# A change to a kernel

A Trainium2 kernel in raw Bass. Each change is traced through the code before it is run; then its result is given, and at the end why.

## The inputs

From the reference program:

~~~python
kernel_name = 'mk_metaformer_d2_conv_nchw512_r4_e0ccdc'
~~~

The reference program's inputs, by name, type and shape:

~~~text
x: float32 [16, 128, 24, 24]
L0_conv_codebook: float32 [1024]
L0_conv_bias: float32 [128]
L0_ffn_Wg: float32 [128, 8]
L0_ffn_W1: float32 [8, 128, 512]
L0_ffn_W2: float32 [8, 512, 128]
L1_conv_bias: float32 [128]
L1_conv_up_filter: float32 [12]
L1_conv_down_filter: float32 [12]
L1_ffn_router_w: float32 [128, 8]
L1_ffn_w1: float32 [8, 128, 256]
L1_ffn_w2: float32 [8, 256, 128]
L1_ffn_w3: float32 [8, 128, 256]
~~~

## The kernel

This version passes the check below. Parts that the changes do not touch are left out, as marked.

~~~python
from contextlib import ExitStack, contextmanager
import numpy as np
import concourse.bass as bass
from concourse import mybir
F32 = mybir.dt.float32
F32R = mybir.dt.float32r
BF16 = mybir.dt.bfloat16
I32 = mybir.dt.int32
U32 = mybir.dt.uint32
ALU = mybir.AluOpType
ACT = mybir.ActivationFunctionType
AX = mybir.AxisListType
P = 128
IMAGES, SIDE = 16, 24
PIXELS = SIDE * SIDE
TOKENS = IMAGES * PIXELS
TILES = TOKENS // P
# ... lines 18 to 25 stand in the diff
NORM_STEPS, PICK_STEPS, PLACE_STEPS = 3, 5, 4
CGS, CIN = 5, 26
CP = CGS * SIDE
# ... lines 29 to 34 left out
WRING, NRING = 4, 3
ROWS = 5
TPX = ROWS * SIDE
QT = 5
IG = 4
IMAGE_GROUPS = IMAGES // IG
GROUPS = IMAGE_GROUPS * QT
NC = IG * P
CHOICES = 2 * IG
ANSWERS = GROUPS * TPX * CHOICES
# ... lines 45 to 68 left out
def need(eng, sem, value, beat=None):
    if isinstance(value, int) and value <= 0:
        return
    eng.wait_ge(sem, value)
    if beat is not None:
        eng.sem_inc(beat, 1)
# ... lines 75 to 88 left out
class Chain:
    def __init__(self, eng, sem, base=0):
        self.eng, self.sem, self.base, self.n = eng, sem, base, 0
    def after(self, ins, beat=None):
        ins.then_inc(self.sem, 1)
        self.n += 1
        need(self.eng, self.sem, self.base + self.n, beat)
def conv0_phase(nc, io, r, xs, x):
    with ExitStack() as ctx:
        sb = lambda n, s, d=F32: ctx.enter_context(nc.sbuf_tensor(n, s, d))
        sem = ctx.enter_context(stage_semaphores(nc, ""))
# ... lines 100 to 111 left out
        x_in = [sem(f"c0_x_in{i}") for i in range(4)]
        w_in = [sem(f"c0_w_in{i}") for i in range(WRING)]
# ... lines 114 to 163 left out
            def high_w(i):
                act.wait_ge(w_in[i % WRING], 16 * (i // WRING + 1))
                if i >= 2:
                    act.wait_ge(acc_ready, i - 1)
                nc.scalar.activation(wh[0:CP, i % 2], wring[0:CP, i % WRING], ACT.Copy).then_inc(wh_ready, 1)
# ... lines 169 to 224 left out
        def _(dve):
# ... lines 226 to 241 left out
            def low_w(i):
                dve.wait_ge(wh_ready, i + 1)
                nc.vector.tensor_tensor(wl[0:CP, i % 2], wring[0:CP, i % WRING], wh[0:CP, i % 2].bitcast(F32), ALU.subtract
                                        ).then_inc(w_free, 1)
# ... lines 246 to 274 left out
            nc.vector.tensor_tensor(rstd[0:CP], rstd[0:CP], check[0:CP], ALU.mult).then_inc(rstd_ready, 1)
# ... lines 276 to 288 left out
class Routing:
    def __init__(self, nc, ctx):
        sb = lambda n, s, d=F32: ctx.enter_context(nc.sbuf_tensor(n, s, d))
        self.x = sb("x", [P, GROUPS, IG, CGS * CIN])
        self.ident = sb("ident", [P, P])
        self.before = sb("before", [P, P], BF16)
        self.ones = sb("ones", [P, P], BF16)
        self.blank = sb("blank", [P, EXPERTS, PAY])
# ... lines 297 to 299 left out
        self.dest = sb("dest", [P, GROUPS, CHOICES])
        self.wg = sb("wg", [P, 2, EXPERTS])
        self.table = sb("table", [1, 2, TABLE], I32)
        self.gh = sb("gh", [P, N_UP * PPX], F32R)
        self.gl = sb("gl", [P, N_UP * PPX], F32R)
        self.down = sb("down", [P, N_DOWN * TPX])
# ... lines 306 to 313 stand in the diff
    eng.dma_start(wt.w2[:].rearrange("p (e k) -> p e k", e=EXPERTS)[:, :, 0:k2 * P],
                  io[f"w2_{layer}"].rearrange("p e c d -> p e (c d)")).then_inc(w_in, 16)
class Norm:
    def __init__(self, nc, ctx, sem, name, eps, beat):
        sb = lambda n, s: ctx.enter_context(nc.sbuf_tensor(f"{name}_{n}", s, F32))
        self.nc, self.eps = nc, eps
        self.stats, self.mv = sb("stats", [P, IG, 6]), sb("mv", [P, IG, 2])
        self.rstd, self.shift = sb("rstd", [P, IG]), sb("shift", [P, IG])
        self.chain, self.beat = sem(f"{name}_chain"), beat
        self.var_ready, self.std_ready, self.shifted, self.applied = (sem(f"{name}_{n}") for n in ("var", "std", "shift", "applied"))
def norm_measure(m, dve, ig, q, x):
    nc, px, g = m.nc, pixels(q), QT * ig + q
    ch = Chain(dve, m.chain, NORM_STEPS * g)
    for t in range(IG):
        ins = nc.vector.bn_stats(m.stats[0:px, t, :], x[:, t, :])
    ch.after(ins, m.beat)
    for t in range(IG):
        ins = nc.vector.bn_aggr(m.mv[0:px, t, :], m.stats[0:px, t, :])
# ... lines 332 to 339 left out
    ch = Chain(dve, m.chain, NORM_STEPS * g + 2)
# ... lines 341 to 346 left out
def norm_apply_by_act(m, act, ig, q, out, x):
    px = pixels(q)
    need(act, m.shifted, QT * ig + q + 1, m.beat)
    for t in range(IG):
        ins = m.nc.scalar.activation(out[:, t, :], x[:, t, :], ACT.Identity, bias=m.shift[0:px, t:t + 1],
                                     scale=m.rstd[0:px, t:t + 1])
    ins.then_inc(m.applied, 1)
class Router:
    def __init__(self, nc, ctx, sem, r, layer, xs, beat):
        sb = lambda n, s, d=F32: ctx.enter_context(nc.sbuf_tensor(f"r{layer}_{n}", s, d))
        ps = lambda n: ctx.enter_context(nc.psum_tensor(f"r{layer}_ps_{n}", [P, 512], F32))
        self.nc, self.r, self.layer, self.xs = nc, r, layer, xs
# ... lines 359 to 362 left out
        self.gap, self.ex, self.den = sb("gap", [P, IG]), sb("ex", [P, IG]), sb("den", [P, IG])
        self.onehot, self.picked = sb("onehot", [P, IG, 2, EXPERTS]), sb("picked", [P, IG, EXPERTS], BF16)
        self.earlier = sb("earlier", [P, EXPERTS], BF16)
        self.group_sum = sb("group_sum", [P, EXPERTS])
        self.rank, self.prod = sb("rank", [P, IG * EXPERTS]), sb("prod", [P, IG, 2, EXPERTS])
        self.slot_f, self.slot = sb("slot_f", [P, CHOICES]), sb("slot", [P, QT, CHOICES], I32)
        self.count, self.tail_i = sb("count", [P, EXPERTS]), sb("tail_i", [1, EXPERTS], I32)
# ... lines 370 to 403 left out
        ins = ro.nc.tensor.transpose(ro.ps_t[:, t * P:t * P + px], ro.xn[0:px, q, 0, t, 0:P], ro.r.ident[0:px, 0:px])
# ... lines 405 to 416 left out
        ins = ro.nc.tensor.matmul(ro.ps_l[0:px, t * EXPERTS:(t + 1) * EXPERTS], ro.xnt[:, t, 0:px],
                                    ro.r.wg[:, ro.layer, :], start=True, stop=True)
# ... lines 419 to 421 left out
    ch = Chain(dve, ro.chain, (PICK_STEPS + PLACE_STEPS) * g)
    need(dve, ro.logits_ready, g + 1, ro.beat)
    cols = lambda t: ro.ps_l[0:px, t * EXPERTS:(t + 1) * EXPERTS]
    for t in range(IG):
        ins = nc.vector.max(ro.top[0:px, t, :], cols(t))
    ch.after(ins, ro.beat)
    for t in range(IG):
        ins = nc.vector.max_index(ro.top_at[0:px, t, :], ro.top[0:px, t, :], cols(t))
# ... lines 430 to 441 left out
def route_ranks(ro, pe, ig, q, tb=None):
# ... lines 443 to 456 left out
    ch = Chain(dve, ro.chain, (PICK_STEPS + PLACE_STEPS) * g + PICK_STEPS)
# ... lines 458 to 491 left out
        sb = lambda n, s, d=F32: ctx.enter_context(nc.sbuf_tensor(f"tables_{n}", s, d))
        self.nc, self.ro, self.r = nc, ro, r
        n, m = self.PART, self.TABLE_END
        self.part = (sb("wide", [1, n, EXPERTS], BF16), *(sb(k, [1, n])[:] for k in ("expert", "pack", "past", "past_e")))
        cut = lambda at, size: room[:, at:at + size]
# ... lines 497 to 499 left out
        self.n_i, self.n, self.upto = sb("n_i", [1, EXPERTS], I32), sb("n", [1, EXPERTS]), sb("upto", [1, EXPERTS])
        self.done = sb("done", [1, EXPERTS + 1])
# ... lines 502 to 505 left out
    ch = Chain(dve, tb.chain, tb.steps)
    return ch
def tables_prepare(tb, dve):
    no = tb.r.block_no[:, 0:EXPERTS]
# ... lines 510 to 513 left out
    tb.steps = 2
# ... lines 515 to 518 left out
    wide, expert, _, _, past_e = scratch
# ... lines 520 to 524 left out
    nc, (wide, _, _, past, past_e) = tb.nc, scratch
# ... lines 526 to 534 left out
    nc, (_, expert, pack, _, _) = tb.nc, scratch
# ... lines 536 to 543 left out
    nc, ro, ch = tb.nc, tb.ro, tables_chain(tb, dve)
# ... lines 545 to 561 left out
    tb.steps = ch.base + ch.n
def tables_rest(tb, dve, step):
    nc, ro, r, ch = tb.nc, tb.ro, tb.r, tables_chain(tb, dve)
    if step == 0:
        need(dve, ro.counted, 1)
        ch.after(nc.vector.tensor_copy(ro.count[0:1], ro.ps_rank[0:1, 0:EXPERTS]))
        nc.vector.tensor_tensor(ro.tail_i[:], ro.count[0:1], r.region[0:1, 0:EXPERTS], ALU.add).then_inc(ro.tail_ready, 1)
# ... lines 569 to 582 left out
    tb.steps = ch.base + ch.n
def route_store_tail(ro, sp, e):
    if e == 0:
        sp.wait_ge(ro.tail_ready, 1)
    end = sp.value_load(ro.tail_i[0:1, e:e + 1], min_val=0, max_val=EXPERTS * REGION - P)
# ... lines 588 to 597 stand in the diff
MOVED_BY_SP = tuple(g for g in range(GROUPS) if g not in MOVED_BY_ACT + MOVED_BY_POOL)
POOL_LANDING = 2
MOVED_BY_HARDWARE = sorted(MOVED_BY_ACT + MOVED_BY_SP)
def landing_of(g):
    slots, n, first = ((POOL_LANDING, MOVED_BY_POOL.index(g), LANDING - POOL_LANDING) if g in MOVED_BY_POOL
# ... lines 603 to 605 left out
def first_of(part):
    return PARTS[part - 1][1] if part else 0
def part_after(g):
    return next((k for k, (n, _) in enumerate(PARTS) if n == g + 1), None)
def batch_of_group(g):
    return next(k for k, (_, end) in enumerate(BATCHES) if g < end)
class FirstTables:
    def __init__(self, nc, ctx, sem, r):
        sb = lambda n, s, d=F32: ctx.enter_context(nc.sbuf_tensor(f"parts_{n}", s, d))
        self.nc, self.r = nc, r
        most = max(blocks - first_of(k) for k, (_, blocks) in enumerate(PARTS))
        self.n_i, self.tail_i = sb("n_i", [1, EXPERTS], I32), sb("tail_i", [1, EXPERTS], I32)
        self.n, self.left, self.less = sb("n", [1, EXPERTS]), sb("left", [1, EXPERTS]), sb("less", [1, EXPERTS])
        self.below, self.sums = sb("below", [1, EXPERTS, EXPERTS]), sb("sums", [1, EXPERTS, EXPERTS])
        self.upto, self.lim, self.taken = sb("upto", [1, EXPERTS]), sb("lim", [1, EXPERTS]), sb("taken", [1, EXPERTS])
        self.done = sb("done", [1, EXPERTS + 1])
        self.wide, self.expert, self.past = sb("wide", [1, most, EXPERTS]), sb("expert", [1, most]), sb("past", [1, most])
        self.chain_sem = sem("parts_chain")
        self.counted, self.count_read, self.ready, self.tail_ready = (
            sem("parts_" + n) for n in ("counted", "count_read", "ready", "tail_ready"))
def parts_prepare(tb, ch):
    no = tb.r.block_no[:, 0:EXPERTS]
# ... lines 628 to 630 left out
def parts_count(tb, dve, ch, k, counts):
    nc, last = tb.nc, k == len(PARTS) - 1
# ... lines 633 to 641 stand in the diff
    first = first_of(k)
    size = PARTS[k][1] - first
    wide, expert, past = tb.wide[:, 0:size], tb.expert[:, 0:size], tb.past[:, 0:size]
    spread = lambda v: v.unsqueeze(1).to_broadcast([1, size, EXPERTS])
# ... lines 646 to 650 left out
    elif step == 1:
# ... lines 652 to 654 left out
        ch.after(nc.vector.tensor_tensor(wide, wide, spread(tb.less[:]), ALU.mult))
    elif step == 2:
        nc.vector.tensor_scalar(r.table[:, 1, first:first + size], expert, float(EXPERTS - 1), float(FF), ALU.min, ALU.mult
# ... lines 658 to 665 stand in the diff
        nc.vector.tensor_tensor(tb.taken[:, 1:EXPERTS], tb.lim[:, 1:EXPERTS], tb.lim[:, 0:EXPERTS - 1], ALU.subtract)
        ch.after(nc.vector.tensor_copy(tb.taken[:, 0:1], tb.lim[:, 0:1]))
        need(dve, tb.ready, 2 * (k + 1))
        ch.after(nc.vector.tensor_tensor(tb.done[:, 0:EXPERTS], tb.done[:, 0:EXPERTS], tb.taken[:], ALU.add))
class FirstRouter:
    def __init__(self, nc, ctx, sem, r, xs, ps_t, ps_lr, ps_early):
        sb = lambda n, s, d=F32: ctx.enter_context(nc.sbuf_tensor(f"r0_{n}", s, d))
        self.nc, self.r, self.xs = nc, r, xs
# ... lines 674 to 678 left out
        self.gap, self.half = sb("gap", [P, IG]), sb("half", [P, IG])
        self.onehot, self.picked = sb("onehot", [P, IG, 2, EXPERTS]), sb("picked", [P, IG, EXPERTS], BF16)
        self.earlier, self.group_sum = sb("earlier", [P, EXPERTS], BF16), sb("group_sum", [P, EXPERTS])
        self.rank, self.prod = sb("rank", [P, IG * EXPERTS]), sb("prod", [P, IG, 2, EXPERTS])
        self.slot_f, self.slot = sb("slot_f", [P, CHOICES]), sb("slot", [P, QT, CHOICES], I32)
        self.scattered = [sem(f"scattered{q}") for q in range(QT)]
        self.landing = sb("landing", [P, LANDING, CGS, IG, CIN])
        self.x_in = [sem(f"x_in{s}") for s in range(LANDING)]
# ... lines 687 to 696 left out
    def counts(self):
# ... lines 698 to 704 left out
def first_move(ro, eng, c0_x, g):
    ig, q = divmod(g, QT)
    (slot, _, last), rows = landing_of(g), pixels(q) // SIDE
    if last is not None:
        eng.wait_ge(ro.x_copied, last + 1)
# ... lines 710 to 714 left out
    px, (slot, turn, _) = pixels(g % QT), landing_of(g)
# ... lines 716 to 725 left out
        ins = nc.vector.bn_stats(ro.stats[0:px, g % 2, t, :], ro.r.x[0:px, g, t, 0:P])
# ... lines 727 to 731 left out
        ins = nc.vector.bn_aggr(ro.mv[0:px, g, t, :], ro.stats[0:px, g % 2, t, :])
    ins.then_inc(ro.spread, 1)
def first_variance(ro, dve, k):
    begin, end = BATCHES[k]
# ... lines 736 to 739 left out
    begin, end = BATCHES[k]
# ... lines 741 to 743 left out
    begin, end = BATCHES[k]
# ... lines 745 to 755 left out
        ins = ro.nc.scalar.activation(ro.xn[0:px, q, 0, t, 0:P], ro.r.x[0:px, g, t, 0:P], ACT.Identity, bias=ro.shift[0:px, g, t:t + 1],
                                      scale=ro.rstd[0:px, g, t:t + 1])
# ... lines 758 to 763 left out
def first_turn(ro, pe, g):
    px, q = pixels(g % QT), g % QT
    need(pe, ro.applied, g + 1)
    need(pe, ro.xnt_ready, g)
    for t in range(IG):
        ins = ro.nc.tensor.transpose(ro.ps_t[:, t * P:t * P + px], ro.xn[0:px, q, 0, t, 0:P], ro.r.ident[0:px, 0:px])
    ins.then_inc(ro.turned, 1)
# ... lines 771 to 776 left out
def first_logits(ro, tb, pe, g):
    px = pixels(g % QT)
    need(pe, ro.xnt_ready, g + 1)
    need(pe, ro.picked_ready, g)
    if g >= BEFORE:
        need(pe, ro.slot_ready, g)
        need(pe, tb.count_read, sum(n <= g for n, _ in PARTS))
    for t in range(IG):
        ins = ro.nc.tensor.matmul(ro.logits(g)[:, t * EXPERTS:(t + 1) * EXPERTS], ro.xnt[:, t, 0:px], ro.r.wg[:, 0, :], start=True, stop=True)
    ins.then_inc(ro.logits_ready, 1)
def first_top(ro, dve, ch, g):
    nc, px = ro.nc, pixels(g % QT)
    need(dve, ro.logits_ready, g + 1)
    cols = lambda t: ro.logits(g)[:, t * EXPERTS:(t + 1) * EXPERTS]
    for t in range(IG):
        ins = nc.vector.max(ro.top[0:px, t, :], cols(t))
# ... lines 793 to 795 left out
        ins = nc.vector.max_index(ro.top_at[0:px, t, :], ro.top[0:px, t, :], cols(t))
# ... lines 797 to 804 left out
def first_half(ro, act, g):
    px = pixels(g % QT)
    need(act, ro.gap_ready, g + 1)
    ro.nc.scalar.activation(ro.half[0:px], ro.gap[0:px], ACT.Tanh, scale=-0.5).then_inc(ro.half_ready, 1)
def first_ranks(ro, pe, g):
    nc, px = ro.nc, pixels(g % QT)
    need(pe, ro.picked_ready, g + 1)
    out = lambda t: ro.ranks(g)[:, t * EXPERTS:IG * EXPERTS]
    nc.tensor.matmul(out(0), ro.r.before[0:px, 0:px], ro.picked[0:px].rearrange("p t e -> p (t e)"), start=True, stop=False)
    for t in range(IG - 1):
        nc.tensor.matmul(out(t + 1), ro.r.ones[0:px, 0:px],
                         ro.picked[0:px, t, :].unsqueeze(1).to_broadcast([px, IG - 1 - t, EXPERTS]), start=False, stop=False)
    nc.tensor.matmul(out(0), ro.r.ones[:, 0:px], ro.earlier[:].unsqueeze(1).to_broadcast([P, IG, EXPERTS]),
                     start=False, stop=True).then_inc(ro.rank_ready, 1)
def first_count(ro, tb, pe, k):
    need(pe, ro.slot_ready, PARTS[k][0])
    ro.nc.tensor.matmul(ro.counts(), ro.r.ones[:], ro.earlier[:], start=True, stop=True).then_inc(tb.counted, 1)
def first_place(ro, dve, ch, g):
# ... lines 823 to 833 left out
    nc.vector.tensor_copy(ro.slot[0:px, q], ro.slot_f[0:px]).then_inc(ro.slot_ready, 1)
def first_scatter(ro, pool, g, c):
# ... lines 836 to 838 left out
        need(pool, ro.slot_ready, g + 1)
    t, k = divmod(c, 2)
# ... lines 841 to 927 stand in the diff
        taken = [0]
# ... lines 929 to 947 stand in the diff
                for dst, name in ((fa, "up_a"), (fb, "up_b"), (r.down[:], "down_a"), (down_b, "down_b")):
                    sp.dma_start(dst, io[name].rearrange("p m k -> p (m k)")).then_inc(factors_in, 16)
# ... lines 950 to 954 left out
            def begin_part(k):
                sp.wait_ge(tb.ready, 2 * (k + 1))
# ... lines 957 to 964 stand in the diff
                    sp.wait_ge(tails, 16 * EXPERTS)
            for g in MOVED_BY_SP:
                first_move(ro, sp, c0_x, g)
                if g == MOVED_BY_SP[3]:
                    weights_load(wt, sp, io, 0, w_in)
            for s in range(LANDING):
# ... lines 971 to 986 stand in the diff
                first_copy_x(ro, act, n)
            for g in range(BEFORE + 1):
# ... lines 989 to 997 left out
                first_copy_rows(ro, act, g)
                first_copy_turned(ro, act, g)
# ... lines 1000 to 1029 stand in the diff
            for g in MOVED_BY_POOL:
                first_move(ro, pool, c0_x, g)
# ... lines 1032 to 1044 stand in the diff
            def weights(b):
                w[b] = pe.value_load(r.table[0:1, 1, b:b + 1], min_val=0, max_val=(EXPERTS - 1) * FF)
            for g in range(BEFORE + 1):
# ... lines 1048 to 1096 stand in the diff
            def table(k, step):
                if step == 0:
                    parts_count(tb, dve, tch, k, ro.counts()[0:1])
                else:
                    parts_step(tb, dve, tch, k, step - 1)
# ... lines 1102 to 1109 left out
            for g in range(BEFORE):
# ... lines 1111 to 1121 left out
                        first_variance(ro, dve, 2)
                elif g == 2:
                    first_scale(ro, dve, ch, 2)
# ... lines 1125 to 1159 stand in the diff
                elif s == FACTORS + 1:
                    nc.vector.tensor_tensor(r.down[:], r.down[:], down_b, ALU.mult)
                elif s == FACTORS + 2:
                    dve.wait_ge(gh_ready, 1)
                    nc.vector.tensor_tensor(r.gl[:], fa, r.gh[:].bitcast(F32), ALU.subtract)
class Experts:
    U, AHEAD = 8, 7
    STEPS = BLOCKS // U
    def __init__(self, nc, sem, r, wt, layer, xs, ys, sbuf, psum, beat, turn_b=None):
        self.nc, self.r, self.wt, self.layer, self.xs, self.ys, self.beat, self.turn_b = nc, r, wt, layer, xs, ys, beat, turn_b
        self.chunks = FF // P if layer == 0 else FF // P // 2
        self.hid = self.chunks * P
        self.xg, self.dest, self.weight, self.xh, self.xl, self.gate, self.h, self.ht, self.y = sbuf
        self.ps_x, self.ps_h, self.ps_ht, self.ps_y = psum
        self.x_in = [sem(f"x_in{s}") for s in range(self.U)]
        self.stored = [sem(f"stored{s}") for s in range(self.U)]
        (self.x_turned, self.x_split, self.h_ready, self.gated, self.hid_ready, self.h_turned, self.ht_ready, self.y_done,
         self.y_ready, self.hi_done) = (
            sem(n) for n in ("x_turned", "x_split", "h_ready", "gated", "hid_ready", "h_turned", "ht_ready", "y_done",
                             "y_ready", "hi_done"))
    def written_out(self, step, second_part=None):
        for it in range(self.STEPS):
# ... lines 1182 to 1198 left out
def experts_load(ex, sp, second_part=None, besides=None):
    U, AHEAD = ex.U, ex.AHEAD
# ... lines 1201 to 1216 left out
def experts_scatter(ex, pool):
    U = ex.U
# ... lines 1219 to 1369 left out
    def __init__(self, nc, ctx, sem, r, ys, ring, beat):
        self.nc, self.r, self.ring = nc, r, ring
        self.places = ys[0:ANSWERS].rearrange("(g p n) c -> p g (n c)", p=TPX, n=CHOICES)
        self.y = ctx.enter_context(nc.sbuf_tensor(f"answers_{ring}", [P, ring, IG, 2, P], F32))
        self.y_in = [sem(f"y_in{i}") for i in range(ring)]
        self.half, self.added, self.beat = sem("half"), sem("added"), beat
# ... lines 1376 to 1388 left out
def conv1_expert1_phase(nc, io, r, wt, xs, ys, kept):
    with ExitStack() as ctx:
# ... lines 1391 to 1396 left out
        BATCHES = (PAIRS + 1) // 2
# ... lines 1398 to 1413 left out
        MEASURE, ROOT, SCALE, HIGH, SPLIT = ([ROWS * q - n for q in range(QT)] for n in (8, 6, 5, 4, 3))
        DOWN = [last_pair(q) + LAG for q in range(QT)]
        after = lambda n: [s + n for s in DOWN]
        U = Experts.U
# ... lines 1418 to 1538 left out
            def room(what, s):
                if what == "x" and s == 0 or what == "ht":
                    pe.wait_ge(z_added, QT * ALL)
                elif what == "x":
                    pe.wait_ge(ro.xnt_ready, QT * ALL)
                elif what == "h":
                    pe.wait_ge(y_copied, PAIRS * ALL)
                    pe.wait_ge(w_low, EXPERTS)
                elif s % 2 == 0:
                    pe.wait_ge(ro.picked_ready, QT * ALL)
                else:
                    pe.wait_ge(ro.tail_ready, 1)
# ... lines 1551 to 1601 left out
        def _(dve):
# ... lines 1603 to 1633 left out
            def step(it, n):
# ... lines 1635 to 1655 left out
                if e is not None:
                    dve.wait_ge(w_high, e + 1)
                    cols = slice(e * FF, (e + 1) * FF)
# ... lines 1659 to 1665 left out
def combine_phase(nc, r, ys, out, kept):
    with ExitStack() as ctx:
        sem = ctx.enter_context(stage_semaphores(nc, "m_", kept))
        an = Answers(nc, ctx, sem, r, ys, QT, sem("beat"))
        stored = sem("stored")
        block = ctx.enter_context(nc.Block(no_gpsimd_drain=True))
        @block.sync
        def _(sp):
            groups(sp, lambda ig, q: answers_load(an, sp, ig, q))
        @block.vector
        def _(dve):
            groups(dve, lambda ig, q: answers_add(an, dve, nc.vector, ig, q))
        @block.scalar
        def _(act):
            def store(ig, q):
                need(act, an.added, QT * ig + q + 1)
                act.dma_start(tile_of(out, ig, q), r.x[0:pixels(q), bass.ds(QT * ig + q, 1), :, 0:P].rearrange("p a t c -> p (a t) c")
                              ).then_inc(stored, 16)
            groups(act, store)
            act.wait_ge(stored, 16 * GROUPS)
def host_layouts(a):
# ... lines 1687 to 1720 left out
    io["ident"] = np.eye(P, dtype=f32)
    io["before"] = (p[:, None] < p[None, :]).astype(f32)
    io["iota8"] = np.broadcast_to(np.arange(EXPERTS, dtype=f32), (P, IG, 2, EXPERTS)).reshape(P, CHOICES * EXPERTS)
# ... lines 1724 to 1733 stand in the diff
    pix = (np.arange(P) < TPX)[:, None]
    fa, fb = np.zeros((P, N_UP, PPX), f32), np.zeros((P, N_UP, PPX), f32)
# ... lines 1736 to 1752 left out
    io["down_a"], io["down_b"] = fa, fb
    io["bias1"] = np.ascontiguousarray(np.broadcast_to(np.asarray(a["L1_conv_bias"]), (1, IG, P))).reshape(1, NC)
# ... lines 1755 to 1761 stand in the diff
        with ExitStack() as inner:
            x = inner.enter_context(nc.sbuf_tensor("c0_x", [P, NW, CIN], F32))
            conv0_phase(nc, io, r, xs, x)
            wt = ExpertWeights(nc, inner, 0)
            route0_expert0_phase(nc, io, r, wt, xs, ys, x, kept)
        with ExitStack() as inner:
            wt = ExpertWeights(nc, inner, 1)
# ... lines 1769 to 1782 left out
~~~

## The check

Each version is built for the chip and then run in the instruction-level simulator with its race detector on. The run must end, and the outputs must be finite and agree with the reference within bounds. A version can fail by a data race, a semaphore race, a deadlock, NaN or inf, wrong values, a read of memory that it has not written, or a refusal by the build. The simulator fills memory that was never written with NaN and refuses most reads of bytes that still belong to an earlier tile. The race detector takes semaphore waits and drains, with what follows from them, as order. Queue order serves between TensorE's matmuls and transposes, except in the row-tile case below; on another engine it does not order a compute instruction's write after an earlier compute instruction's read, whatever the distance. It also counts as data races, when nothing orders them, two engines on one PSUM bank and 32-partition quadrant, reads included; two matmuls from different row tiles of one tiling mode into one bank and quadrant; and two Pool instructions in which different Q7 cores both read or both write the same 16 partitions, the cores being counted from each operand's start partition. A wait on an engine's compute instruction covers its earlier compute instructions. Most reads of SBUF or PSUM bytes last written under another tensor's name are refused, padding included.

## Change 1, to the kernel above

~~~diff
--- before.py
+++ after.py
@@ -18,8 +18,10 @@
 EXPERTS = 8
 FF = 512
 BLOCKS = 2 * TILES + EXPERTS
+PAIR = 2 * P
+FIRST_BLOCKS = (2 * TOKENS + EXPERTS * (PAIR - 1)) // PAIR
 TABLE = BLOCKS + 8
-REGION = TOKENS + P
+REGION = TOKENS + PAIR
 SPARE = TABLE - 2 * TILES
 PAY = 132
 DEST, WEIGHT = P, P + 1
@@ -306,8 +308,13 @@
 class ExpertWeights:
     def __init__(self, nc, ctx, layer):
         sb = lambda n, d=F32: ctx.enter_context(nc.sbuf_tensor(f"{n}_{layer}", [P, EXPERTS * FF], d))
-        self.w1h, self.w1l, self.w2 = sb("w1h", F32R), sb("w1l", F32R), sb("w2")
-        self.w1f = self.w1l[:].bitcast(F32)
+        self.w2 = sb("w2")
+        if layer == 0:
+            self.w1 = sb("w1")
+            self.w1f = self.w1[:]
+        else:
+            self.w1h, self.w1l = sb("w1h", F32R), sb("w1l", F32R)
+            self.w1f = self.w1l[:].bitcast(F32)
 def weights_load(wt, eng, io, layer, w_in):
     k2 = FF // P if layer == 0 else FF // P // 2
     eng.dma_start(wt.w1f, io[f"w1_{layer}"].rearrange("p e f -> p (e f)")).then_inc(w_in, 16)
@@ -588,10 +595,10 @@
     sp.dma_start(ro.xs[bass.ds(end, P), :], ro.r.blank[:, e, :]).then_inc(ro.tails, 16)
 def sure_blocks(groups_in):
     choices = 2 * IG * sum(pixels(g % QT) for g in range(groups_in))
-    return -(-(choices - EXPERTS * (P - 1)) // P)
+    return max(0, -(-(choices - EXPERTS * (PAIR - 1)) // PAIR))
 BEFORE = 6
 LANDING = 8
-PARTS = ((3, 15), (5, 29), (8, 50), (10, 65), (13, 86), (15, 101), (18, 123), (GROUPS, BLOCKS))
+PARTS = (*((n, sure_blocks(n)) for n in (4, 6, 8, 10, 12, 14, 16, 18)), (GROUPS, FIRST_BLOCKS))
 assert all(blocks <= sure_blocks(n) for n, blocks in PARTS[:-1])
 BATCHES = ((0, 1), (1, 5), (5, 9), (9, 14), (14, GROUPS))
 MOVED_BY_ACT, MOVED_BY_POOL = (1,), (4, 6, 8)
@@ -633,9 +640,9 @@
     need(dve, tb.counted, k + 1)
     if last:
         nc.vector.tensor_tensor(tb.tail_i[:], counts, tb.r.region[0:1, 0:EXPERTS], ALU.add).then_inc(tb.tail_ready, 1)
-    nc.vector.tensor_scalar(tb.n_i[:], counts, float(P - 1 if last else 0), None, ALU.add).then_inc(tb.count_read, 1)
+    nc.vector.tensor_scalar(tb.n_i[:], counts, float(PAIR - 1 if last else 0), None, ALU.add).then_inc(tb.count_read, 1)
     need(dve, tb.count_read, k + 1)
-    ch.after(nc.vector.tensor_scalar(tb.n_i[:], tb.n_i[:], 7, None, ALU.arith_shift_right))
+    ch.after(nc.vector.tensor_scalar(tb.n_i[:], tb.n_i[:], 8, None, ALU.arith_shift_right))
     ch.after(nc.vector.tensor_copy(tb.n[:], tb.n_i[:]))
 def parts_step(tb, dve, ch, k, step):
     nc, r = tb.nc, tb.r
@@ -658,8 +665,8 @@
                                 ).then_inc(tb.ready, 1)
         ch.after(nc.vector.tensor_reduce(past, wide, AX.X, ALU.add))
         ch.after(nc.vector.scalar_tensor_tensor(past, past, -1.0, r.block_no[:, 0:size], ALU.mult, ALU.add))
-        ch.after(nc.vector.scalar_tensor_tensor(past, expert, float(REGION // P), past, ALU.mult, ALU.add))
-        nc.vector.tensor_scalar(r.table[:, 0, first:first + size], past, tb.done[:, 0:1], float(P), ALU.add, ALU.mult
+        ch.after(nc.vector.scalar_tensor_tensor(past, expert, float(REGION // PAIR), past, ALU.mult, ALU.add))
+        nc.vector.tensor_scalar(r.table[:, 0, first:first + size], past, tb.done[:, 0:1], float(PAIR), ALU.add, ALU.mult
                                 ).then_inc(tb.ready, 1)
     elif k < len(PARTS) - 1:
         ch.after(nc.vector.tensor_scalar(tb.lim[:], tb.upto[:], float(size), None, ALU.min))
@@ -841,87 +848,93 @@
     ro.nc.gpsimd.indirect_dma_start(ro.xs, bass.IndirectOffsetOnAxis(ap=ro.slot[0:px, q, c:c + 1], axis=0),
                                     ro.xn[0:px, q, k, t, :], None).then_inc(ro.scattered[q], 16)
 class FirstExperts:
-    U, AHEAD = 8, 7
-    def __init__(self, nc, sem, r, wt, xs, ys, room, xhl, ps_xy, ps_h, ps_ht):
+    U, AHEAD, YU = 6, 5, 4
+    CHUNKS = FF // P
+    def __init__(self, nc, sem, r, wt, xs, ys, room, w1, ps_xy, ps_h):
+        self.w1 = w1
         self.nc, self.r, self.wt, self.xs, self.ys = nc, r, wt, xs, ys
-        self.xg = room(self.U * PAY).rearrange("p (u c) -> p u c", u=self.U)
-        self.dest, self.weight = room(self.U).bitcast(I32), room(self.U)
-        self.xh, self.xl = xhl
-        self.h, self.ht = (room(2 * FF).rearrange("p (i c) -> p i c", i=2) for _ in range(2))
-        self.y = room(self.U * P).rearrange("p (u c) -> p u c", u=self.U)
-        self.ps_xy, self.ps_h, self.ps_ht = ps_xy, ps_h, ps_ht
+        self.xg = room(self.U * 2 * PAY).rearrange("p (u i c) -> p u i c", u=self.U, i=2)
+        self.dest = room(self.U * 2).bitcast(I32).rearrange("p (u i) -> p u i", i=2)
+        self.xt = room(2 * PAIR).rearrange("p (b t) -> p b t", b=2)
+        self.ht = room(2 * self.CHUNKS * PAIR).rearrange("p (b c t) -> p b c t", b=2, c=self.CHUNKS)
+        self.y = room(self.YU * PAIR).rearrange("p (u i c) -> p u i c", u=self.YU, i=2)
+        self.ps_xy, self.ps_h = ps_xy, ps_h
         self.x_in = [sem(f"block_in{s}") for s in range(self.U)]
-        self.stored = [sem(f"stored{s}") for s in range(self.U)]
-        (self.x_turned, self.hi_done, self.x_split, self.h_ready, self.hid_ready, self.h_turned, self.ht_ready, self.y_done,
-         self.y_ready) = (sem(n) for n in ("x_turned", "hi_done", "x_split", "h_ready", "hid_ready", "h_turned", "ht_ready",
-                                           "y_done", "y_ready"))
+        self.stored = [sem(f"stored{s}") for s in range(self.YU)]
+        (self.x_turned, self.x_ready, self.w1_ready, self.h_ready, self.hid_ready, self.y_done, self.y_ready) = (
+            sem(n) for n in ("x_turned", "x_ready", "w1_ready", "h_ready", "hid_ready", "y_done", "y_ready"))
     def ps_x(self, b):
-        return self.ps_xy[b % 2][:, 0:P]
-    def ps_y(self, b):
-        return self.ps_xy[(b + 1) % 2][:, P:2 * P]
+        return self.ps_xy[b % 2][:, 0:PAIR]
+    def ps_y(self, b, i):
+        return self.ps_xy[b % 2][:, PAIR + i * P:PAIR + (i + 1) * P]
+    def ps_hid(self, b, c):
+        return self.ps_h[b % 2][c // 2][:, c % 2 * PAIR:(c % 2 + 1) * PAIR]
 def block_load(ex, sp, b):
     slot = b % ex.U
-    start = sp.value_load(ex.r.table[0:1, 0, b:b + 1], min_val=0, max_val=EXPERTS * REGION + (SPARE - 1) * P)
-    need(sp, ex.x_split, b - ex.U + 1)
-    sp.dma_start(ex.xg[:, slot, :], ex.xs[bass.ds(start, P), :]).then_inc(ex.x_in[slot], 16)
+    start = sp.value_load(ex.r.table[0:1, 0, b:b + 1], min_val=0, max_val=EXPERTS * REGION + SPARE * P - PAIR)
+    need(sp, ex.y_ready, 2 * (b - ex.U + 1))
+    sp.dma_start(ex.xg[:, slot], ex.xs[bass.ds(start, PAIR), :].rearrange("(i p) c -> p i c", p=P)).then_inc(ex.x_in[slot], 16)
 def block_turn_x(ex, pe, b):
     need(pe, ex.x_in[b % ex.U], 16 * (b // ex.U + 1))
-    need(pe, ex.y_ready, b - 4)
-    ex.nc.tensor.transpose(ex.ps_x(b), ex.xg[:, b % ex.U, 0:P], ex.r.ident[:]).then_inc(ex.x_turned, 1)
-def block_split(ex, dve, b):
+    need(pe, ex.y_ready, 2 * (b - 3))
+    for i in range(2):
+        ins = ex.nc.tensor.transpose(ex.ps_x(b)[:, i * P:(i + 1) * P], ex.xg[:, b % ex.U, i, 0:P], ex.r.ident[:])
+    ins.then_inc(ex.x_turned, 1)
+def block_copy_x(ex, dve, b):
     nc, i, slot = ex.nc, b % 2, b % ex.U
+    for n in range(max(0, b - ex.U), b - ex.U + 1):
+        need(dve, ex.stored[n % ex.YU], 32 * (n // ex.YU + 1))
     need(dve, ex.x_turned, b + 1)
-    need(dve, ex.h_ready, b - 1)
-    need(dve, ex.stored[slot], 16 * (b // ex.U))
-    nc.vector.tensor_copy(ex.xh[:, i, :], ex.ps_x(b)).then_inc(ex.hi_done, 1)
-    nc.vector.tensor_copy(ex.dest[:, slot:slot + 1], ex.xg[:, slot, DEST:DEST + 1])
-    nc.vector.tensor_copy(ex.weight[:, slot:slot + 1], ex.xg[:, slot, WEIGHT:WEIGHT + 1])
-    need(dve, ex.hi_done, b + 1)
-    nc.vector.tensor_tensor(ex.xl[:, i, :], ex.ps_x(b), ex.xh[:, i, :].bitcast(F32), ALU.subtract).then_inc(ex.x_split, 1)
-def block_first_product(ex, pe, b, w):
-    nc, wt, i = ex.nc, ex.wt, b % 2
-    need(pe, ex.x_split, b + 1)
-    need(pe, ex.hid_ready, b - 1)
-    nc.tensor.matmul(ex.ps_h[i][:], ex.xl[:, i, :], wt.w1h[:, bass.ds(w, FF)], start=True, stop=False)
-    nc.tensor.matmul(ex.ps_h[i][:], ex.xh[:, i, :], wt.w1l[:, bass.ds(w, FF)], start=False, stop=False)
-    nc.tensor.matmul(ex.ps_h[i][:], ex.xh[:, i, :], wt.w1h[:, bass.ds(w, FF)], start=False, stop=True).then_inc(ex.h_ready, 1)
+    need(dve, ex.h_ready, 2 * (b - 1))
+    nc.vector.tensor_copy(ex.dest[:, slot, :], ex.xg[:, slot, :, DEST])
+    nc.vector.tensor_copy(ex.xt[:, i, :], ex.ps_x(b)).then_inc(ex.x_ready, 1)
+def block_copy_w1(ex, dve, b):
+    w = dve.value_load(ex.r.table[0:1, 1, b:b + 1], min_val=0, max_val=(EXPERTS - 1) * FF)
+    need(dve, ex.h_ready, 2 * (b - 1))
+    ex.nc.vector.tensor_copy(ex.w1[:, b % 2, :], ex.wt.w1[:, bass.ds(w, FF)]).then_inc(ex.w1_ready, 1)
+def block_first_product(ex, pe, b):
+    nc, i = ex.nc, b % 2
+    need(pe, ex.x_ready, b + 1)
+    need(pe, ex.w1_ready, b + 1)
+    for c in range(ex.CHUNKS):
+        if c % 2 == 0:
+            need(pe, ex.hid_ready, 2 * (b - 2) + c // 2 + 1)
+        ins = nc.tensor.matmul(ex.ps_hid(b, c), ex.w1[:, i, c * P:(c + 1) * P], ex.xt[:, i, :], start=True, stop=True)
+        if c % 2:
+            ins.then_inc(ex.h_ready, 1)
 def block_activate(ex, act, b):
-    need(act, ex.h_ready, b + 1)
-    need(act, ex.h_turned, b - 1)
-    ex.nc.scalar.activation(ex.h[:, b % 2, :], ex.ps_h[b % 2][:], ACT.Silu).then_inc(ex.hid_ready, 1)
-def block_turn_h(ex, pe, b):
-    need(pe, ex.hid_ready, b + 1)
-    need(pe, ex.ht_ready, b - 1)
-    for c in range(FF // P):
-        ins = ex.nc.tensor.transpose(ex.ps_ht[b % 2][:, c * P:(c + 1) * P], ex.h[:, b % 2, c * P:(c + 1) * P], ex.r.ident[:])
-    ins.then_inc(ex.h_turned, 1)
-def block_copy_turned(ex, dve, b):
-    need(dve, ex.h_turned, b + 1)
-    need(dve, ex.y_done, b - 1)
-    ex.nc.vector.tensor_copy(ex.ht[:, b % 2, :], ex.ps_ht[b % 2][:]).then_inc(ex.ht_ready, 1)
+    for half in range(2):
+        need(act, ex.h_ready, 2 * b + half + 1)
+        need(act, ex.y_done, 2 * (b - 1))
+        ex.nc.scalar.activation(ex.ht[:, b % 2, 2 * half:2 * half + 2, :], ex.ps_h[b % 2][half][:].rearrange("p (c t) -> p c t", c=2),
+                                ACT.Silu).then_inc(ex.hid_ready, 1)
 def block_second_product(ex, pe, b, w):
-    need(pe, ex.ht_ready, b + 1)
-    need(pe, ex.x_split, min(b + 4, BLOCKS))
-    if b + 4 >= BLOCKS:
-        need(pe, ex.y_ready, b - 1)
-    for c in range(FF // P):
-        ins = ex.nc.tensor.matmul(ex.ps_y(b), ex.ht[:, b % 2, c * P:(c + 1) * P], ex.wt.w2[:, bass.ds(w + c * P, P)],
-                                  start=c == 0, stop=c == FF // P - 1)
-    ins.then_inc(ex.y_done, 1)
+    need(pe, ex.x_ready, min(b + 3, FIRST_BLOCKS))
+    need(pe, ex.y_ready, 2 * (b - 1))
+    for i in range(2):
+        for c in range(ex.CHUNKS):
+            if i == 0 and c % 2 == 0:
+                need(pe, ex.hid_ready, 2 * b + c // 2 + 1)
+            ins = ex.nc.tensor.matmul(ex.ps_y(b, i), ex.ht[:, b % 2, c, i * P:(i + 1) * P], ex.wt.w2[:, bass.ds(w + c * P, P)],
+                                      start=c == 0, stop=c == ex.CHUNKS - 1)
+        ins.then_inc(ex.y_done, 1)
 def block_answer(ex, act, b):
     slot = b % ex.U
-    need(act, ex.y_done, b + 1)
-    ex.nc.scalar.activation(ex.y[:, slot, :], ex.ps_y(b), ACT.Copy, scale=ex.weight[:, slot:slot + 1]).then_inc(ex.y_ready, 1)
-def block_scatter(ex, pool, b):
-    slot = b % ex.U
-    need(pool, ex.y_ready, b + 1)
-    ex.nc.gpsimd.indirect_dma_start(ex.ys, bass.IndirectOffsetOnAxis(ap=ex.dest[:, slot:slot + 1], axis=0), ex.y[:, slot, :], None
-                                    ).then_inc(ex.stored[slot], 16)
+    need(act, ex.stored[b % ex.YU], 32 * (b // ex.YU))
+    need(act, ex.y_done, 2 * b + 2)
+    for i in range(2):
+        ex.nc.scalar.activation(ex.y[:, b % ex.YU, i, :], ex.ps_y(b, i), ACT.Copy, scale=ex.xg[:, slot, i, WEIGHT:WEIGHT + 1]
+                                ).then_inc(ex.y_ready, 1)
+def block_scatter(ex, pool, b, i):
+    need(pool, ex.y_ready, 2 * b + i + 1)
+    ex.nc.gpsimd.indirect_dma_start(ex.ys, bass.IndirectOffsetOnAxis(ap=ex.dest[:, b % ex.U, i:i + 1], axis=0),
+                                    ex.y[:, b % ex.YU, i, :], None).then_inc(ex.stored[b % ex.YU], 16)
 def route0_expert0_phase(nc, io, r, wt, xs, ys, c0_x, kept):
     with ExitStack() as ctx:
         sem = ctx.enter_context(stage_semaphores(nc, "r0_", kept))
         bank = lambda n: ctx.enter_context(nc.psum_tensor(f"r0_ps_{n}", [P, 512], F32))
-        ps_xy, ps_h, ps_ht = ([bank(f"{n}{i}") for i in range(2)] for n in ("xy", "h", "ht"))
+        ps_xy = [bank(f"xy{i}") for i in range(2)]
+        ps_h = [[bank(f"h{i}{half}") for half in range(2)] for i in range(2)]
         ro = FirstRouter(nc, ctx, sem, r, xs, bank("t"), bank("lr"), ps_xy[0])
         tb = FirstTables(nc, ctx, sem, r)
         flat = c0_x[:].rearrange("p n c -> p (n c)")
@@ -929,19 +942,17 @@
         def room(cols):
             taken[0] += cols
             return flat[:, taken[0] - cols:taken[0]]
-        xhl = [ctx.enter_context(nc.sbuf_tensor(f"e0_{n}", [P, 2, P], F32R)) for n in ("xh", "xl")]
-        ex = FirstExperts(nc, sem, r, wt, xs, ys, room, xhl, ps_xy, ps_h, ps_ht)
+        ex = FirstExperts(nc, sem, r, wt, xs, ys, room, ctx.enter_context(nc.sbuf_tensor("e0_w1", [P, 2, FF], F32)), ps_xy, ps_h)
         fa, fb, down_b = room(N_UP * PPX), room(N_UP * PPX), room(N_DOWN * TPX)
-        w_in, w_high, w_low, tails, factors_in, g_ready, gh_ready = (
-            sem(n) for n in ("w_in", "w_high", "w_low", "tails", "factors_in", "g", "gh"))
+        w_in, tails, factors_in, g_ready, gh_ready = (
+            sem(n) for n in ("w_in", "tails", "factors_in", "g", "gh"))
         block = ctx.enter_context(nc.Block(no_gpsimd_drain=True))
-        PICK = {g: (15 * (g - BEFORE)) // 2 for g in range(BEFORE, GROUPS)}
+        PICK = {g: 7 * (g - BEFORE) for g in range(BEFORE, GROUPS)}
         AHEAD = ex.AHEAD
         MEASURE = {g: n * 5 // 2 for n, g in enumerate(range(BATCHES[2][1], GROUPS))}
         VARIANCE = {k: MEASURE[end - 1] + 2 for k, (_, end) in enumerate(BATCHES) if k > 2}
         FACTORS = PARTS[-2][1] - 4
         at = lambda steps, s, n=0: [g for g, first in steps.items() if first + n == s]
-        cols = lambda e: slice(e * FF, (e + 1) * FF)
         @block.sync
         def _(sp):
             def load_factors():
@@ -957,8 +968,8 @@
                 if k == len(PARTS) - 1:
                     sp.wait_ge(tb.tail_ready, 1)
                     for e in range(EXPERTS):
-                        end = sp.value_load(tb.tail_i[0:1, e:e + 1], min_val=0, max_val=EXPERTS * REGION - P)
-                        sp.dma_start(xs[bass.ds(end, P), :], r.blank[:, e, :]).then_inc(tails, 16)
+                        end = sp.value_load(tb.tail_i[0:1, e:e + 1], min_val=0, max_val=EXPERTS * REGION - PAIR)
+                        sp.dma_start(xs[bass.ds(end, PAIR), :], io["blank_pairs"][e]).then_inc(tails, 16)
                 for q in range(QT):
                     need(sp, ro.scattered[q], 16 * CHOICES * len(range(q, PARTS[k][0], QT)))
                 if k == len(PARTS) - 1:
@@ -971,16 +982,13 @@
                 sp.wait_ge(ro.x_in[s], 16 * CGS * sum(landing_of(g)[0] == s for g in range(GROUPS)))
             for b in range(AHEAD):
                 load(b)
-            for s in range(BLOCKS):
-                if s + AHEAD < BLOCKS:
+            for s in range(FIRST_BLOCKS):
+                if s + AHEAD < FIRST_BLOCKS:
                     load(s + AHEAD)
                 if s == PARTS[-3][1]:
                     load_factors()
         @block.scalar
         def _(act):
-            def high_w(e):
-                act.wait_ge(w_in, 32)
-                nc.scalar.activation(wt.w1h[:, cols(e)], wt.w1f[:, cols(e)], ACT.Copy).then_inc(w_high, 1)
             for g in MOVED_BY_ACT:
                 first_move(ro, act, c0_x, g)
             for n in range(2):
@@ -1000,30 +1008,27 @@
                 if 0 < g < BEFORE:
                     for n in range(3 * g + 2, 3 * g + 5):
                         first_copy_x(ro, act, n)
-                for e in range(EXPERTS):
-                    if 2 + e // 2 == g:
-                        high_w(e)
             block_activate(ex, act, 0)
-            block_activate(ex, act, 1)
-            for s in range(BLOCKS):
-                if s:
-                    block_answer(ex, act, s - 1)
-                if s + 2 < BLOCKS:
-                    block_activate(ex, act, s + 2)
-                for k in at(VARIANCE, s, 1):
+            def route(v):
+                for k in at(VARIANCE, v, 1):
                     first_root(ro, act, k)
-                for g in at(PICK, s, 2):
+                for g in at(PICK, v, 2):
                     first_half(ro, act, g)
-                for g in at(PICK, s, -3):
+                for g in at(PICK, v, -3):
                     first_copy_turned(ro, act, g)
-                for g in at(PICK, s, -4):
+                for g in at(PICK, v, -4):
                     first_copy_rows(ro, act, g)
-                for g in at(PICK, s, -5):
+                for g in at(PICK, v, -5):
                     first_normalise(ro, act, g)
+            for s in range(FIRST_BLOCKS):
+                if s + 1 < FIRST_BLOCKS:
+                    block_activate(ex, act, s + 1)
+                route(2 * s)
+                block_answer(ex, act, s)
+                route(2 * s + 1)
                 if s == FACTORS + 1:
                     act.wait_ge(g_ready, 1)
                     nc.scalar.activation(r.gh[:], fa, ACT.Copy).then_inc(gh_ready, 1)
-            block_answer(ex, act, BLOCKS - 1)
         @block.gpsimd
         def _(pool):
             first_clear(ro, pool)
@@ -1032,13 +1037,13 @@
             for g in range(BEFORE):
                 for c in range(CHOICES):
                     first_scatter(ro, pool, g, c)
-            for b in range(BLOCKS):
-                block_scatter(ex, pool, b)
+            for v in range(2 * FIRST_BLOCKS):
+                block_scatter(ex, pool, v // 2, v % 2)
                 for n in range(CHOICES):
-                    for g in at(PICK, b, 1 + n - n // 4):
+                    for g in at(PICK, v, 1 + n - n // 4):
                         first_scatter(ro, pool, g, n)
-            for s in range(ex.U):
-                pool.wait_ge(ex.stored[s], 16 * (BLOCKS // ex.U))
+            for s in range(ex.YU):
+                pool.wait_ge(ex.stored[s], 32 * len(range(s, FIRST_BLOCKS, ex.YU)))
         @block.tensor
         def _(pe):
             w = {}
@@ -1048,49 +1053,45 @@
                 if g:
                     first_ranks(ro, pe, g - 1)
                 first_turn(ro, pe, g)
+                if g == BEFORE and part_after(g - 1) is not None:
+                    first_count(ro, tb, pe, part_after(g - 1))
                 first_logits(ro, tb, pe, g)
-                if g and part_after(g - 1) is not None:
+                if 0 < g < BEFORE and part_after(g - 1) is not None:
                     first_count(ro, tb, pe, part_after(g - 1))
+            def route(v):
+                for g in at(PICK, v, 2):
+                    first_ranks(ro, pe, g)
+                for g in at(PICK, v, 4):
+                    if part_after(g) is not None:
+                        first_count(ro, tb, pe, part_after(g))
+                for g in at(PICK, v, -2):
+                    if g > BEFORE:
+                        first_logits(ro, tb, pe, g)
+                for g in at(PICK, v, -4):
+                    first_turn(ro, pe, g)
             pe.wait_ge(tb.ready, 2)
-            for b in range(3):
+            for b in range(2):
                 weights(b)
             for b in range(2):
                 block_turn_x(ex, pe, b)
-            pe.wait_ge(w_low, EXPERTS)
-            for b in range(2):
-                block_first_product(ex, pe, b, w[b])
-            block_turn_x(ex, pe, 2)
-            for s in range(BLOCKS):
-                block_turn_h(ex, pe, s)
-                if s + 3 < BLOCKS:
-                    block_turn_x(ex, pe, s + 3)
-                if s:
-                    block_second_product(ex, pe, s - 1, w[s - 1])
-                if s + 2 < BLOCKS:
-                    block_first_product(ex, pe, s + 2, w[s + 2])
-                if s + 3 < BLOCKS:
+            pe.wait_ge(w_in, 32)
+            block_first_product(ex, pe, 0)
+            for s in range(FIRST_BLOCKS):
+                if s + 2 < FIRST_BLOCKS:
+                    block_turn_x(ex, pe, s + 2)
+                if s + 1 < FIRST_BLOCKS:
+                    block_first_product(ex, pe, s + 1)
+                route(2 * s)
+                if s + 2 < FIRST_BLOCKS:
                     for k in range(1, len(PARTS)):
-                        if s + 3 == first_of(k):
+                        if s + 2 == first_of(k):
                             pe.wait_ge(tb.ready, 2 * (k + 1))
-                    weights(s + 3)
-                for g in at(PICK, s, 2):
-                    first_ranks(ro, pe, g)
-                for g in at(PICK, s, 4):
-                    if part_after(g) is not None:
-                        first_count(ro, tb, pe, part_after(g))
-                for g in at(PICK, s, -2):
-                    if g > BEFORE:
-                        first_logits(ro, tb, pe, g)
-                for g in at(PICK, s, -4):
-                    first_turn(ro, pe, g)
-            block_second_product(ex, pe, BLOCKS - 1, w[BLOCKS - 1])
+                    weights(s + 2)
+                block_second_product(ex, pe, s, w[s])
+                route(2 * s + 1)
         @block.vector
         def _(dve):
             ch, tch = Chain(dve, ro.chain_sem), Chain(dve, tb.chain_sem)
-            def low_w(e):
-                dve.wait_ge(w_high, e + 1)
-                nc.vector.tensor_tensor(wt.w1l[:, cols(e)], wt.w1f[:, cols(e)], wt.w1h[:, cols(e)].bitcast(F32), ALU.subtract
-                                        ).then_inc(w_low, 1)
             def pick(g):
                 first_top(ro, dve, ch, g)
                 first_pick(ro, dve, ch, g)
@@ -1125,35 +1126,41 @@
                 elif g == 3:
                     for n in range(4):
                         table(0, 1 + n)
-                for e in range(EXPERTS):
-                    if 2 + e // 2 == g:
-                        low_w(e)
-            for b in range(3):
-                block_split(ex, dve, b)
-            for s in range(BLOCKS):
-                block_copy_turned(ex, dve, s)
-                if s + 3 < BLOCKS:
-                    block_split(ex, dve, s + 3)
-                if s < 4:
-                    table(1, 1 + s)
-                for g in at(PICK, s, 0):
+            def route(v):
+                if v < 4:
+                    table(1, 1 + v)
+                for g in at(PICK, v, 0):
                     first_top(ro, dve, ch, g)
-                for g in at(PICK, s, 1):
+                for g in at(PICK, v, 1):
                     first_pick(ro, dve, ch, g)
-                for g in at(PICK, s, 3):
+                for g in at(PICK, v, 3):
                     first_place(ro, dve, ch, g)
                 for n in range(5):
-                    for g in at(PICK, s, 4 + n):
+                    for g in at(PICK, v, 4 + n):
                         if part_after(g) is not None:
                             table(part_after(g), n)
-                for g in at(MEASURE, s, 0):
+                for g in at(MEASURE, v, 0):
                     first_measure(ro, dve, g)
-                for g in at(MEASURE, s, 1):
+                for g in at(MEASURE, v, 1):
                     first_spread(ro, dve, g)
-                for k in at(VARIANCE, s, 0):
+                for k in at(VARIANCE, v, 0):
                     first_variance(ro, dve, k)
-                for k in at(VARIANCE, s, 2):
+                for k in at(VARIANCE, v, 2):
                     first_scale(ro, dve, ch, k)
+            dve.wait_ge(tb.ready, 2)
+            dve.wait_ge(w_in, 32)
+            for b in range(2):
+                block_copy_w1(ex, dve, b)
+                block_copy_x(ex, dve, b)
+            for s in range(FIRST_BLOCKS):
+                if s + 2 < FIRST_BLOCKS:
+                    for k in range(1, len(PARTS)):
+                        if s + 2 == first_of(k):
+                            dve.wait_ge(tb.ready, 2 * (k + 1))
+                    block_copy_w1(ex, dve, s + 2)
+                    block_copy_x(ex, dve, s + 2)
+                route(2 * s)
+                route(2 * s + 1)
                 if s == FACTORS:
                     dve.wait_ge(factors_in, 64)
                     nc.vector.scalar_tensor_tensor(fa, fa, 4.0, fb, ALU.mult, ALU.mult).then_inc(g_ready, 1)
@@ -1724,10 +1731,11 @@
     io["region"] = np.broadcast_to(np.arange(EXPERTS, dtype=f32) * REGION, (P, IG, EXPERTS)).reshape(P, IG * EXPERTS)
     io["block_no"] = np.arange(TABLE, dtype=f32).reshape(1, TABLE)
     io["dest"] = (np.arange(GROUPS)[:, None] * TPX * CHOICES + p[:, None, None] * CHOICES + np.arange(CHOICES)).astype(f32)
-    blank = np.zeros((EXPERTS + SPARE, P, PAY), f32)
-    blank[:, :, DEST] = ANSWERS + np.arange((EXPERTS + SPARE) * P).reshape(EXPERTS + SPARE, P)
+    blank = np.zeros((2 * EXPERTS + SPARE, P, PAY), f32)
+    blank[:, :, DEST] = ANSWERS + np.arange((2 * EXPERTS + SPARE) * P).reshape(2 * EXPERTS + SPARE, P)
     io["blank"] = blank[:EXPERTS].transpose(1, 0, 2).reshape(P, EXPERTS * PAY)
-    io["blank_rows"] = blank[EXPERTS:].reshape(SPARE * P, PAY)
+    io["blank_pairs"] = blank[:2 * EXPERTS].reshape(EXPERTS, PAIR, PAY)
+    io["blank_rows"] = blank[2 * EXPERTS:].reshape(SPARE * P, PAY)
     fu, fd = np.asarray(a["L1_conv_up_filter"]), np.asarray(a["L1_conv_down_filter"])
     h, w = np.arange(P) // SIDE, np.arange(P) % SIDE
     e, j = np.arange(PPX) // UP, np.arange(PPX) % UP
@@ -1755,7 +1763,7 @@
     return {k: np.ascontiguousarray(v) for k, v in io.items()}
 def metaformer(nc, io, out):
     dram = lambda n, rows, cols: nc.dram_tensor(n, (rows, cols), F32).ap()
-    xs, ys = dram("routed", EXPERTS * REGION + SPARE * P, PAY), dram("answers", ANSWERS + (EXPERTS + SPARE) * P, P)
+    xs, ys = dram("routed", EXPERTS * REGION + SPARE * P, PAY), dram("answers", ANSWERS + (2 * EXPERTS + SPARE) * P, P)
     kept = []
     with ExitStack() as ctx:
         r = Routing(nc, ctx)
~~~

### Trace

1. Hunks, in order.
- Constants: PAIR = 256, FIRST_BLOCKS, REGION = TOKENS + 256.
- Layer 0 `w1` becomes one F32 tensor in place of `w1h` and `w1l`.
- `sure_blocks` and `PARTS` are in pairs.
- `parts_count` rounds by 255 and shifts by 8; `parts_step` uses REGION // PAIR and PAIR.
- `FirstExperts` and the `block_*` functions: six xg slots, four y slots, the hidden activations produced already transposed, `ps_h` as four banks, no `ps_ht`.
- Phase set-up: new `e0_w1`, `PICK` = 7 per group in half-steps.
- SP: 256-row tails from `blank_pairs`. Act, Pool, PE and DVE loops: rewritten over 79 blocks.
- Host `blank` arrays and the size of `ys` grow.

2. Constants. TOKENS = 9216 and TILES = 72, so BLOCKS = 152, TABLE = 160, SPARE = 16. FIRST_BLOCKS = 20472 // 256 = 79. REGION = 9472 = 37·256 = 74·128, exact for both layers. Groups hold 120 pixels, and 96 when q = 4. `sure_blocks` for 4, 6, ..., 18 gives 8, 14, 22, 29, 36, 44, 50, 58. Each is the ceiling of (choices − 2040)/256, a lower bound on the sum of floors. The last part covers 58..78.

3. Do the spare blocks fit? The true total lies between 72 and 79, so at most 7 blocks are unused. They need 7·256 = 1792 rows, and the spare area has 16·128 = 2048. The bound `EXPERTS * REGION + SPARE * P - PAIR` admits them. A tail starts at most at 7·REGION + 9216 = 8·REGION − 256, equal to the new max. Dummy destinations: the pairs use 0..2047 past ANSWERS and the blank rows 2048..4095; `ys` has 32·128 = 4096. All fit without overlap.

4. PSUM banks. xy 2 + h 4 + t + lr = 8, the full set. Space: w1 saves 16 KiB a partition, `e0_w1` takes 4 KiB and xh/xl returned 2 KiB. Rooms in c0_x now total 1584 + 12 + 512 + 2048 + 1024 = 5180 columns, against 1056 + 16 + 2048 + 1024 = 4144 before. NW, N_UP and PPX are not printed, so the fit with fa, fb and down_b cannot be formed.

5. xy bank, block b. x uses columns 0:256 and y 256:512 of bank b % 2. `block_turn_x(b)` runs at s = b−2, before `block_second_product(b-2)`, so the last y there is b−4. `need(pe, ex.y_ready, 2 * (b - 3))` covers it. DVE's read of x(b−2) ended before first product b−2, by `x_ready` ≥ b−1. Does y(b) collide with DVE reading x(b+2)? `need(pe, ex.x_ready, min(b + 3, FIRST_BLOCKS))` stops that. Act's read of y(b−2) is covered by `y_ready` ≥ 2(b−1). Act reads y only after `y_done` ≥ 2b+2, when both halves are written.

6. Accumulation. y(b,0) finishes its four matmuls before y(b,1) starts with a flag that clears the bank's bits; the Trainium skill's PSUM page makes that harmful only for an open group. In `ps_hid` every matmul is start and stop. Before chunks 0 and 2, PE waits `hid_ready` ≥ 2(b−2)+1 and +2, so Act has left each half bank.

7. SBUF reuse.
- xt and `e0_w1` slot b % 2: `h_ready` ≥ 2(b−1) means first product b−2 is done.
- ht: `y_done` ≥ 2(b−1) before Act writes.
- xg slot b % 6: SP waits `y_ready` ≥ 2(b−5), so Act's scale reads of block b−6 are over, and through y_done and x_ready PE's and DVE's reads as well.
- dest, b = 6: the loop gives n = 0 and waits stored[0] ≥ 32; b = 5 gives an empty range, rightly. b = 78: n = 72, stored[0] ≥ 608.
- y: stored[b % 4] ≥ 32·(b//4), block b−4 landed.

Two scatters share one stored semaphore. The DMA page warns that a partial value tells nothing, but every wait asks for both at the full 32, and the next pair is issued only after that. The final waits are 32·20 for slots 0..2 and 32·19 for slot 3.

8. New operands. `ex.w1[:, i, c·128:]` is [128,128] F32, the moving xt is [128,256] F32, and the output is 256 columns in one bank. The product is W1ᵀx = hᵀ, which `ht[:, b%2, c, i·128:]` then feeds as stationary. The Silu input is rearranged to [128,2,256], matching the output. `e0_w1` is written by DVE before PE reads it, through `w1_ready`. DVE's copy waits `w_in` 32, and PE's w2 use follows its own `w_in` 32. The removed high/low passes took only waits that these replace.

9. Table timing in the prologue. Part 0 now ends at group 4 and part 1 at group 6 = BEFORE. PE issues count 0 at g = 4, after logits 4. Count 1 is issued at g = 6 before `first_logits(6)`, which needs `count_read` ≥ 2; the opposite order would hang, and the moved line avoids it. DVE's `elif g == 3` runs steps 1..4 of part 0. The call `table(0, 0)` lies in left-out lines. Step 0 needs slot_ready 4, hence place(3) first; a form keyed on `part_after(g)` fits, but it cannot be confirmed here.

10. Steady state. PICK[7] = 7: count and table step 0 at v = 11, logits 8 at v = 12 needs count_read 3, in order. Part 2 is ready at v = 14, and DVE first waits for it at s = 12. Part 5: table v 53..57, needed at s = 34. Part 8: PICK[19] = 91, table v 95..99 (s ≤ 49), needed at s = 56. Its last scatter is at v = 98, Pool block 49, before load 58 is needed at PE s = 56. No part waits for its own blocks.

11. Cycles. PE at s: turn s+2, first s+1, second s. Second(s) needs DVE copy s+2, which needs first product s (done at s−1) and stored s−4. Act's activate(s+1) needs second(s−1). Pool at block s−4 reaches only groups with PICK+1 ≤ 2s−7, whose place at PICK+3 precedes DVE step s. No cycle.

12. Statistics and factors. MEASURE ends at 25; VARIANCE is 12 and 27; scales at 14 and 29; normalise 9 at 16 and 14 at 51. Factors load at SP s = 50 and are used at 54..56, under 79. PE, SP and DVE read table cells only after `tb.ready`.

13. Weighing: no printed line gives a fault. The open places are the c0_x room and the unseen `table(0, 0)` call. The riskiest new access is PE's y write in the bank DVE reads for x(b+2), closed by `need(pe, ex.x_ready, min(b + 3, FIRST_BLOCKS))`. The forecast is a pass.

Verdict before the run: it passes the check (chance of passing: 77 in 100).

### Result

The version passed the check. It also gave the right result on a Trainium2 chip.

## Why change 1 passed

A near version failed with a data race:

~~~text
RaceCondition: Single-core race (core 0)
WRITE(answers) without proper synchronization with prior op WRITE(answers) that updates r0_stored3 to 464, but this WRITE only waited on r0_stored3 >= 448. Both are SDMA packets (numbered per (queue, engine) ring, over the whole run, in the order their producers registered them): prior is packet #293 on SWDGE queue 0 (qPoolDynamic) engine 15; current is packet #294 on SWDGE queue 0 (qPoolDynamic) engine 15: same ring (engine 15), but no packet from #293 up to (not including) #294 carries DMB or WB, and a bit on the later packet itself orders nothing before it. Remedy: DMB or WB on the earlier  [cut]
[cut]
~~~

From that version to this one:

~~~diff
--- before.py
+++ after.py
@@ -970,10 +970,9 @@
                     for e in range(EXPERTS):
                         end = sp.value_load(tb.tail_i[0:1, e:e + 1], min_val=0, max_val=EXPERTS * REGION - PAIR)
-                        for half in range(2):
-                            sp.dma_start(xs[bass.ds(end + half * P, P), :], r.blank[:, e, :]).then_inc(tails, 16)
+                        sp.dma_start(xs[bass.ds(end, PAIR), :], io["blank_pairs"][e]).then_inc(tails, 16)
                 for q in range(QT):
                     need(sp, ro.scattered[q], 16 * CHOICES * len(range(q, PARTS[k][0], QT)))
                 if k == len(PARTS) - 1:
-                    sp.wait_ge(tails, 32 * EXPERTS)
+                    sp.wait_ge(tails, 16 * EXPERTS)
             for g in MOVED_BY_SP:
                 first_move(ro, sp, c0_x, g)
@@ -1733,8 +1732,9 @@
     io["block_no"] = np.arange(TABLE, dtype=f32).reshape(1, TABLE)
     io["dest"] = (np.arange(GROUPS)[:, None] * TPX * CHOICES + p[:, None, None] * CHOICES + np.arange(CHOICES)).astype(f32)
-    blank = np.zeros((EXPERTS + SPARE, P, PAY), f32)
-    blank[:, :, DEST] = ANSWERS + np.arange((EXPERTS + SPARE) * P).reshape(EXPERTS + SPARE, P)
+    blank = np.zeros((2 * EXPERTS + SPARE, P, PAY), f32)
+    blank[:, :, DEST] = ANSWERS + np.arange((2 * EXPERTS + SPARE) * P).reshape(2 * EXPERTS + SPARE, P)
     io["blank"] = blank[:EXPERTS].transpose(1, 0, 2).reshape(P, EXPERTS * PAY)
-    io["blank_rows"] = blank[EXPERTS:].reshape(SPARE * P, PAY)
+    io["blank_pairs"] = blank[:2 * EXPERTS].reshape(EXPERTS, PAIR, PAY)
+    io["blank_rows"] = blank[2 * EXPERTS:].reshape(SPARE * P, PAY)
     fu, fd = np.asarray(a["L1_conv_up_filter"]), np.asarray(a["L1_conv_down_filter"])
     h, w = np.arange(P) // SIDE, np.arange(P) % SIDE
@@ -1764,5 +1764,5 @@
 def metaformer(nc, io, out):
     dram = lambda n, rows, cols: nc.dram_tensor(n, (rows, cols), F32).ap()
-    xs, ys = dram("routed", EXPERTS * REGION + SPARE * P, PAY), dram("answers", ANSWERS + (EXPERTS + SPARE) * P, P)
+    xs, ys = dram("routed", EXPERTS * REGION + SPARE * P, PAY), dram("answers", ANSWERS + (2 * EXPERTS + SPARE) * P, P)
     kept = []
     with ExitStack() as ctx:
~~~

The riskiest place is the pair of scatters that `block_scatter` sends for one block. They share one `stored` semaphore and no wait on it stands between them: Act waits `32 * (b // ex.YU)` once, before both halves. They are safe only if their destination rows differ.

Real rows have their own destinations. Padding rows take theirs from the tail. Here `io["blank_pairs"][e]` holds 256 distinct dummy rows per expert, 2048 in all, and `ys` has room for `(2 * EXPERTS + SPARE) * P` = 4096.

The near version wrote `r.blank[:, e, :]` at `end + half * P` for both halves. Padding rows 128 apart then named the same dummy row of `answers`. Where an expert's last block has over 128 padding rows, both scatters write that row.

The numbers in the message fit. 464 = 16·29 is the first scatter of the fifteenth block in y slot 3, block 59. 448 = 32·14 is Act's wait for that same block, so the second write is likely its other half. The message does not name the blocks.

The rule comes from the message: being on one ring does not order the two writes. Its remedy text names a barrier bit (DMB or WB) on the earlier packet. The DMA page agrees that a shared queue does not order two DMAs, and gives the completion semaphore as the order a kernel author has. The colliding rows lie past ANSWERS, so harm on a chip is doubtful; no chip run of the near version is shown.

The trace in hindsight. The forecast was right. The deciding fact is in step 3: dummy destinations 0..2047 and 2048..4095 inside 4096 rows, "All fit without overlap". Recounted, that holds.

Step 7 then looked at the two scatters sharing a semaphore but tested only the counts. It never asked whether both halves may write one row, so the real risk was closed by step 3 without being named. Step 13 ranked the xy bank as riskiest instead.

Step 4 left the room in `c0_x` open, and step 9 rested on the left-out call of `table(0, 0)`; the pass settles both. The early use of `ps_xy[0]` as `ps_early` was not examined.

To carry over. When a change splits one block's indirect scatter into two with no wait between them for the first one's completion, check that their destination rows are distinct, padding rows included. Trace the dummy indices back to the array that fills the padding, and recount the destination's size.
